# First full kernel for a parallel attention and ternary feed-forward block: five hand-synchronised engine programs, split float32r matmuls, and SBUF and PSUM shared by the two phases

A Trainium2 kernel in raw Bass, reviewed for correctness before it was run.

## The reference

~~~python
import numpy as np
import jax
import jax.numpy as jnp
def _softmax(x, axis=-1):
    return jax.nn.softmax(x, axis=axis)
def _gelu(x):
    return jax.nn.gelu(x, approximate=True)
def _silu(x):
    return jax.nn.silu(x)
def _sigmoid(x):
    return jax.nn.sigmoid(x)
def _layernorm(x, axis=-1, eps=1e-05):
    m = jnp.mean(x, axis=axis, keepdims=True)
    v = jnp.var(x, axis=axis, keepdims=True)
    return (x - m) / jnp.sqrt(v + eps)
def _scatter_add(tgt, idx, src, axis=0):
    return tgt.at[idx].add(src)
def _segment_sum(src, seg, n):
    return jax.ops.segment_sum(src, seg, n)
kernel_name = 'mk_prb_d1_jaxref_r4_ea524c'
def setup_inputs(seed: int=0):
    np.random.seed(seed)
    _w = jnp.asarray
    def _L0_attn_setup():
        import jax, jax.numpy as jnp
        import numpy as np
        B, S, D = (4, 512, 256)
        DK, DV = (256, 256)
        key = jax.random.key(seed)
        ks = jax.random.split(key, 5)
        x = jax.random.normal(ks[0], (B, S, D), dtype=jnp.float32)
        scale = 1.0 / np.sqrt(D)
        Wq = jax.random.normal(ks[1], (D, DK), dtype=jnp.float32) * scale
        Wk = jax.random.normal(ks[2], (D, DK), dtype=jnp.float32) * scale
        Wv = jax.random.normal(ks[3], (D, DV), dtype=jnp.float32) * scale
        Wo = jax.random.normal(ks[4], (DV, DV), dtype=jnp.float32) * (1.0 / np.sqrt(DV))
        return {'x': x, 'Wq': Wq, 'Wk': Wk, 'Wv': Wv, 'Wo': Wo}
    _L0_attn_in = _L0_attn_setup()
    def _L0_ffn_setup():
        import jax, jax.numpy as jnp
        import numpy as np
        D_IN, D_HID = (256, 1024)
        def _ternary(key, shape):
            return jax.random.randint(key, shape, -1, 2).astype(jnp.float32)
        def _tlin(x, w, s):
            return jnp.einsum('bsi,oi->bso', x, w) * s
        key = jax.random.key(seed)
        ks = jax.random.split(key, 12)
        inv = lambda fan: 1.0 / np.sqrt(fan).astype(np.float32)
        return {'x': jax.random.normal(ks[0], (4, 512, D_IN), dtype=jnp.float32), 'w1_w': _ternary(ks[1], (D_HID, D_IN)), 'w1_s': jax.random.uniform(ks[2], (D_HID,), dtype=jnp.float32) * inv(D_IN), 'w2_w': _ternary(ks[3], (D_HID, D_IN)), 'w2_s': jax.random.uniform(ks[4], (D_HID,), dtype=jnp.float32) * inv(D_IN), 'h1_w': _ternary(ks[5], (D_HID, D_HID)), 'h1_s': jax.random.uniform(ks[6], (D_HID,), dtype=jnp.float32) * inv(D_HID), 'h2_w': _ternary(ks[7], (D_HID, D_HID)), 'h2_s': jax.random.uniform(ks[8], (D_HID,), dtype=jnp.float32) * inv(D_HID), 'w3_w': _ternary(ks[9], (D_IN, D_HID)), 'w3_s': jax.random.uniform(ks[10], (D_IN,), dtype=jnp.float32) * inv(D_HID)}
    _L0_ffn_in = _L0_ffn_setup()
    _d = {'L0_attn_x': _L0_attn_in['x'], 'L0_attn_Wq': _L0_attn_in['Wq'], 'L0_attn_Wk': _L0_attn_in['Wk'], 'L0_attn_Wv': _L0_attn_in['Wv'], 'L0_attn_Wo': _L0_attn_in['Wo'], 'L0_ffn_w1_w': _L0_ffn_in['w1_w'], 'L0_ffn_w1_s': _L0_ffn_in['w1_s'], 'L0_ffn_w2_w': _L0_ffn_in['w2_w'], 'L0_ffn_w2_s': _L0_ffn_in['w2_s'], 'L0_ffn_h1_w': _L0_ffn_in['h1_w'], 'L0_ffn_h1_s': _L0_ffn_in['h1_s'], 'L0_ffn_h2_w': _L0_ffn_in['h2_w'], 'L0_ffn_h2_s': _L0_ffn_in['h2_s'], 'L0_ffn_w3_w': _L0_ffn_in['w3_w'], 'L0_ffn_w3_s': _L0_ffn_in['w3_s']}
    _x0 = _d['L0_attn_x']
    _d['L0_attn_x'] = jax.random.normal(jax.random.fold_in(jax.random.key(seed), 1), (2, 2048, 256), dtype=_x0.dtype)
    del _x0
    return _d
def reference(L0_attn_x, L0_attn_Wq, L0_attn_Wk, L0_attn_Wv, L0_attn_Wo, L0_ffn_w1_w, L0_ffn_w1_s, L0_ffn_w2_w, L0_ffn_w2_s, L0_ffn_h1_w, L0_ffn_h1_s, L0_ffn_h2_w, L0_ffn_h2_s, L0_ffn_w3_w, L0_ffn_w3_s):
    def _L0_attn_ref(x, Wq, Wk, Wv, Wo):
        import jax, jax.numpy as jnp
        import numpy as np
        B, S, D = (4, 512, 256)
        DK, DV = (256, 256)
        dim_k = Wq.shape[1]
        q = x @ Wq
        k = x @ Wk
        v = x @ Wv
        scores = jnp.einsum('bsd,btd->bst', q, k)
        m_inf = -jnp.finfo(scores.dtype).max
        causal_mask = jnp.triu(jnp.ones((q.shape[1], q.shape[1]), dtype=bool), k=1)
        scores = jnp.where(causal_mask[None, :, :], m_inf, scores)
        attn = jax.nn.softmax(scores * dim_k ** (-0.5), axis=-1)
        out = jnp.einsum('bst,btv->bsv', attn, v) @ Wo
        return out
    def _L0_ffn_ref(x, w1_w, w1_s, w2_w, w2_s, h1_w, h1_s, h2_w, h2_s, w3_w, w3_s):
        import jax, jax.numpy as jnp
        import numpy as np
        D_IN, D_HID = (256, 1024)
        def _ternary(key, shape):
            return jax.random.randint(key, shape, -1, 2).astype(jnp.float32)
        def _tlin(x, w, s):
            return jnp.einsum('bsi,oi->bso', x, w) * s
        h = jax.nn.silu(_tlin(x, w1_w, w1_s)) * _tlin(x, w2_w, w2_s)
        h = jax.nn.gelu(_tlin(h, h1_w, h1_s), approximate=False)
        h = jax.nn.gelu(_tlin(h, h2_w, h2_s), approximate=False)
        return _tlin(h, w3_w, w3_s)
    x = L0_attn_x
    xn = _layernorm(x, axis=-1)
    x = x + _L0_attn_ref(xn, L0_attn_Wq, L0_attn_Wk, L0_attn_Wv, L0_attn_Wo) + _L0_ffn_ref(xn, L0_ffn_w1_w, L0_ffn_w1_s, L0_ffn_w2_w, L0_ffn_w2_s, L0_ffn_h1_w, L0_ffn_h1_s, L0_ffn_h2_w, L0_ffn_h2_s, L0_ffn_w3_w, L0_ffn_w3_s)
    return x
_drawn_inputs = setup_inputs
def setup_inputs(seed=0):
    import zlib
    import numpy as np
    out = dict(_drawn_inputs(seed))
    spreads = {}
    factors = {}
    for name, (base, spread) in spreads.items():
        noise = np.random.default_rng([zlib.crc32(name.encode()), seed]).standard_normal(out[name].shape)
        drawn = base * np.exp(spread * noise) if base else spread * noise
        out[name] = jnp.asarray(drawn.astype(out[name].dtype))
    for name, factor in factors.items():
        out[name] = (out[name] * factor).astype(out[name].dtype)
    return out
~~~

## The kernel

A first version; none has passed the check yet.

The kernel computes x + causal attention(LN(x)) + feed-forward(LN(x)) in two phases. The attention phase folds Wq·Wkᵀ and Wv·Wo into two 256×256 products. It runs one batch per trip and keeps matmul accuracy by splitting each operand into a float32r high part and a low remainder. The normalised activations and the attention result go to DRAM, and the second phase streams eight 512-row chunks through the gated feed-forward. A run-time test of the weights' low 12 mantissa bits picks float32r or full fp32 for that phase's matmuls.

~~~python
from contextlib import ExitStack
import concourse.bass as bass
from concourse import mybir
F32 = mybir.dt.float32
F32R = mybir.dt.float32r
BF16 = mybir.dt.bfloat16
I32 = mybir.dt.int32
ALU = mybir.AluOpType
ACT = mybir.ActivationFunctionType
X = mybir.AxisListType.X
P = 128
BANK = 512
B, S, D = 2, 2048, 256
HID = 1024
KD = D // P
KH = HID // P
GROUP = BANK
GROUPS = S // GROUP
TILES = S // P
PER = GROUP // P
CHUNKS = B * GROUPS
LN_EPS = 1e-5
MASKED = -3.0e38
LOW_BITS = 0xFFF
MISC_BANKS = (4, 5, 6)
OUT_BANK = 7
PT_SLOTS = 4
RES_SLOTS = 4
W1, W2, H1, H2, W3 = 0, KD * HID, 2 * KD * HID, 2 * KD * HID + KH * HID, 2 * KD * HID + 2 * KH * HID
WCOLS = W3 + KH * D
CHECK = 512
CHECKS = WCOLS // CHECK // B
CHECK_FROM, CHECK_EACH = 8, 3
def pieces(t):
    return t // PER + 1
def width(t, c):
    return BANK if c < t // PER else (t % PER + 1) * P
def piece(t, c=0):
    return sum(pieces(i) for i in range(t)) + c
PIECES = piece(TILES)
def misc_order():
    order = [("xT", 0, 0), ("xT", 0, 1), ("y", 0, 0), ("y", 0, 1), ("v", 0, 0), ("v", 0, 1)]
    for t in range(TILES):
        g = t // PER + 1
        order += [("pT", t, c) for c in range(min(2, pieces(t)))]
        if g < GROUPS and t % PER == 2:
            order += [("xT", g, 0), ("xT", g, 1)]
        if g < GROUPS and t % PER == 3:
            order += [("y", g, 0), ("y", g, 1), ("v", g, 0), ("v", g, 1)]
        order += [("pT", t, c) for c in range(2, pieces(t))]
    return {use: n for n, use in enumerate(order)}
MISC = misc_order()
MISC0 = 2
def misc_bank(use):
    return MISC_BANKS[MISC[use] % len(MISC_BANKS)]
def misc_count(b, use):
    return b * len(MISC) + (MISC0 + MISC[use] + 1)
def build(nc, x, wqT, wkT, wvT, wo, w1T, w2T, h1T, h2T, w3T, s1, s2, sh1, sh2, s3, out):
    xf = x.rearrange("b s d -> (b s) d")
    outf = out.rearrange("b s d -> (b s) d")
    raw = [nc.dram_tensor(f"raw_{n}", w.shape, F32, kind="Internal").ap()
           for n, w in (("w1", w1T), ("w2", w2T), ("h1", h1T), ("h2", h2T), ("w3", w3T))]
    xn_dram = nc.dram_tensor("xn_dram", [CHUNKS * P, 2 * KD * GROUP], F32, kind="Internal").ap()
    res_dram = nc.dram_tensor("res_dram", [B * S, D], F32, kind="Internal").ap()
    with ExitStack() as ctx:
        def sb(name, shape, dt):
            return ctx.enter_context(nc.sbuf_tensor(name, shape, dt))
        def sem(name):
            return ctx.enter_context(nc.semaphore(name))
        weights = sb("weights", [P, WCOLS], F32R)
        XT, VV, YT, PT = 0, 2 * KD * S, 2 * KD * S + 2 * TILES * D, 2 * KD * S + 2 * TILES * D + 2 * KD * GROUP
        REGION = PT + PT_SLOTS * 2 * BANK
        region = sb("region", [P, REGION], F32R)
        xnT = region[:, XT:VV].rearrange("p (g l k n) -> p g l k n", g=GROUPS, l=2, k=KD)
        val = region[:, VV:YT].rearrange("p (t l n) -> p t l n", t=TILES, l=2)
        yT = region[:, YT:PT].rearrange("p (l k n) -> p l k n", l=2, k=KD)
        probsT = region[:, PT:REGION].rearrange("p (s l n) -> p s l n", s=PT_SLOTS, l=2)
        CHUNK_COLS, HID_COLS = 2 * KD * GROUP, 2 * KH * GROUP
        chunk_x = region[:, 0:2 * CHUNK_COLS].rearrange("p (u l k n) -> p u l k n", u=2, l=2, k=KD)
        hidden = [region[:, 2 * CHUNK_COLS + i * HID_COLS:2 * CHUNK_COLS + (i + 1) * HID_COLS]
                  .rearrange("p (k l n) -> p k l n", k=KH, l=2) for i in range(2)]
        proj = sb("proj", [P, 2, 2, KD, D], F32R)
        probs = sb("probs", [P, S], F32)
        attn_w = probs[:, :].rearrange("p (w k n) -> p w k n", w=4, k=KD)
        act_out = probs[:, :].rearrange("p (u n) -> p u n", u=4)
        xs = sb("xs", [P, PER, D], F32)
        gated = xs[:, :, :].rearrange("p r n -> p (r n)").rearrange("p (u n) -> p u n", u=2)
        res = sb("res", [P, RES_SLOTS, D], F32)
        ident = sb("ident", [P, P], F32)
        ident_h = sb("ident_h", [P, P], BF16)
        mask = sb("mask", [P, P], BF16)
        low = sb("low", [P, CHECK], I32)
        low_max = sb("low_max", [P, B * CHECKS], F32)
        low_any = sb("low_any", [P, 1], F32)
        ones = sb("ones", [P, 1], F32)
        inexact = sb("inexact", [1, 1], I32)
        scale_in = sb("scale_in", [P, 2, KH], F32)
        scale_hid = sb("scale_hid", [P, 2, KH], F32)
        scale_out = sb("scale_out", [P, D], F32)
        stats = sb("stats", [P, PER, 6], F32)
        moments = sb("moments", [P, PER, 2], F32)
        ln_tmp = sb("ln_tmp", [P, 3, PER], F32)
        rstd0 = sb("rstd0", [P, PER], F32)
        rstd = sb("rstd", [P, PER], F32)
        piece_max = sb("piece_max", [P, 4], F32)
        neg_max = sb("neg_max", [P, 2], F32)
        piece_sum = sb("piece_sum", [P, 2, 4], F32)
        row_sum = sb("row_sum", [P, 1], F32)
        row_inv = sb("row_inv", [P, 1], F32)
        ps = ctx.enter_context(nc.psum_tensor("ps", [P, 8, BANK], F32))
        attn_w_loaded = sem("attn_w_loaded")
        consts_ready = sem("consts_ready")
        pool_fill = sem("pool_fill")
        scales_loaded = sem("scales_loaded")
        raw_copied = sem("raw_copied")
        weights_loaded = sem("weights_loaded")
        x_loaded = sem("x_loaded")
        stats_done = sem("stats_done")
        moments_done = sem("moments_done")
        log_done = sem("log_done")
        rstd0_done = sem("rstd0_done")
        newton_step = sem("newton_step")
        xn_ready = sem("xn_ready")
        misc_full = sem("misc_full")
        misc_hi = sem("misc_hi")
        misc_empty = sem("misc_empty")
        scores_full = sem("scores_full")
        pieces_max_done = sem("pieces_max_done")
        max_ready = sem("max_ready")
        probs_ready = sem("probs_ready")
        out_full = sem("out_full")
        norm_step = sem("norm_step")
        out_evacuated = sem("out_evacuated")
        res_loaded = [sem(f"res_loaded{i}") for i in range(RES_SLOTS)]
        res_stored = [sem(f"res_stored{i}") for i in range(RES_SLOTS)]
        xn_stored = sem("xn_stored")
        low_masked = sem("low_masked")
        low_reduced = sem("low_reduced")
        low_ready = sem("low_ready")
        low_summed = sem("low_summed")
        inexact_ready = sem("inexact_ready")
        chunk_loaded = [sem(f"chunk_loaded{i}") for i in range(2)]
        res_chunk_loaded = sem("res_chunk_loaded")
        pre_full = sem("pre_full")
        act_done = sem("act_done")
        gate_done = sem("gate_done")
        hi_done = sem("hi_done")
        hid_ready = sem("hid_ready")
        ffn_full = sem("ffn_full")
        ffn_scaled = sem("ffn_scaled")
        out_stored = sem("out_stored")
        block = ctx.enter_context(nc.Block())
        def rows(first, n):
            return bass.ds(first, n)
        def in_range(first, most):
            return nc.s_assert_within(first, 0, most, skip_runtime_bounds_check_because="the branch leaves out the last")
        def group_rows(dram, first):
            return dram[rows(first, GROUP), :].rearrange("(r p) d -> p r d", p=P)
        @block.sync
        def _(sp):
            sp.dma_start(xs[:], group_rows(xf, 0)).then_inc(x_loaded, 16)
            for i, w in enumerate((wqT, wkT, wvT, wo)):
                sp.dma_start(attn_w[:, i], w.rearrange("(k p) n -> p k n", p=P)).then_inc(attn_w_loaded, 16)
            for i, s in enumerate((s1, s2)):
                sp.dma_start(scale_in[:, i], s).then_inc(scales_loaded, 16)
            for i, s in enumerate((sh1, sh2)):
                sp.dma_start(scale_hid[:, i], s).then_inc(scales_loaded, 16)
            sp.dma_start(scale_out[:], s3.partition_broadcast(P)).then_inc(scales_loaded, 16)
            with sp.Fori(0, B) as b:
                def load_res(t):
                    sp.dma_start(res[:, t % RES_SLOTS], xf[rows(b * S + t * P, P), :]
                                 ).then_inc(res_loaded[t % RES_SLOTS], 16)
                def store_xn(g):
                    sp.wait_ge(misc_empty, misc_count(b, ("xT", g, 1)))
                    sp.dma_start(xn_dram[rows(b * (GROUPS * P) + g * P, P), :],
                                 xnT[:, g].rearrange("p l k n -> p (l k n)").bitcast(F32)
                                 ).then_inc(xn_stored, 16)
                for t in range(RES_SLOTS - 1):
                    load_res(t)
                for t in range(TILES):
                    g = t // PER
                    if t % PER == 0:
                        if g + 1 < GROUPS:
                            sp.wait_ge(misc_full, misc_count(b, ("xT", g, 1)))
                            sp.dma_start(xs[:], group_rows(xf, b * S + (g + 1) * GROUP)).then_inc(x_loaded, 16)
                        else:
                            with sp.If(b < B - 1):
                                sp.wait_ge(misc_full, misc_count(b, ("xT", g, 1)))
                                sp.dma_start(xs[:], group_rows(xf, in_range((b + 1) * S, B * S - GROUP))).then_inc(x_loaded, 16)
                        store_xn(g)
                    sp.wait_ge(out_evacuated, b * TILES + t + 2)
                    sp.dma_start(res_dram[rows(b * S + t * P, P), :], res[:, t % RES_SLOTS]
                                 ).then_inc(res_stored[t % RES_SLOTS], 16)
                    n = t + RES_SLOTS - 1
                    if n < TILES:
                        if n >= RES_SLOTS:
                            sp.wait_ge(res_stored[n % RES_SLOTS], b * (16 * PER) + 16 * (n // RES_SLOTS))
                        load_res(n)
                for i in range(RES_SLOTS):
                    sp.wait_ge(res_stored[i], b * (16 * PER) + 16 * PER)
            with sp.Fori(0, CHUNKS // 2) as it:
                for u in range(2):
                    c = it * 2 + u
                    sp.dma_start(res[:], group_rows(res_dram, it * (2 * GROUP) + u * GROUP)
                                 ).then_inc(res_chunk_loaded, 16)
                    with sp.If(it < CHUNKS // 2 - 1):
                        sp.wait_ge(pre_full, c * 32 + 16)
                        sp.dma_start(chunk_x[:, u].rearrange("p l k n -> p (l k n)").bitcast(F32),
                                     xn_dram[rows(in_range(it * (2 * P) + (u + 2) * P, (CHUNKS - 1) * P), P), :]
                                     ).then_inc(chunk_loaded[u], 16)
                    sp.wait_ge(out_evacuated, c * PER + (B * TILES + 1 + PER))
                    sp.dma_start(group_rows(outf, it * (2 * GROUP) + u * GROUP), res[:]).then_inc(out_stored, 16)
                    sp.wait_ge(out_stored, c * 16 + 16)
        @block.gpsimd
        def _(pool):
            pool.memset(ident[:], 0.0).then_inc(pool_fill, 1)
            pool.memset(ident_h[:], 0.0).then_inc(pool_fill, 1)
            pool.memset(mask[:], 0.0).then_inc(pool_fill, 1)
            pool.memset(ones[:], 1.0).then_inc(consts_ready, 1)
            pool.wait_ge(pool_fill, 3)
            for i in (ident, ident_h):
                pool.affine_select(out=i[:], in_=i[:], pattern=[[-1, P]], compare_op=ALU.not_equal, fill=1.0,
                                   base=0, channel_multiplier=1).then_inc(consts_ready, 1)
            pool.affine_select(out=mask[:], in_=mask[:], pattern=[[-1, P]], compare_op=ALU.is_ge, fill=MASKED,
                               base=0, channel_multiplier=1).then_inc(consts_ready, 1)
            pool.wait_ge(x_loaded, 16)
            pool.wait_ge(attn_w_loaded, 64)
            for w, r in zip((w1T, w2T, h1T, h2T, w3T), raw):
                pool.dma_start(r, w).then_inc(raw_copied, 16)
            pool.wait_ge(raw_copied, 16 * len(raw))
            for at, r in zip((W1, W2, H1, H2, W3), raw):
                k = r.shape[0] // P
                pool.dma_start(weights[:, at:at + k * r.shape[1]].bitcast(F32).rearrange("p (k n) -> p k n", k=k),
                               r.rearrange("(k p) n -> p k n", p=P)).then_inc(weights_loaded, 16)
        @block.scalar
        def _(act):
            act.preload_act_table_set("natural_log_exp_and_others")
            for i, scale in enumerate((float(D) ** -0.5, 1.0)):
                act.wait_ge(misc_full, i + 1)
                act.activation(proj[:, i, 0].rearrange("p k n -> p (k n)"), ps[:, MISC_BANKS[i]], ACT.Copy,
                               scale=scale).then_inc(misc_hi, 1)
            with act.Fori(0, B) as b:
                def hi_of(use, dst):
                    act.wait_ge(misc_full, misc_count(b, use))
                    n = dst.shape[-1]
                    act.copy(dst, ps[:, misc_bank(use), 0:n]).then_inc(misc_hi, 1)
                def ln_rstd(g):
                    act.wait_ge(moments_done, b * GROUPS + g + 1)
                    act.activation(ln_tmp[:, 0], moments[:, :, 1], ACT.Ln, bias=LN_EPS).then_inc(log_done, 1)
                    act.wait_ge(log_done, b * GROUPS + g + 1)
                    act.activation(rstd0[:], ln_tmp[:, 0], ACT.Exp, scale=-0.5).then_inc(rstd0_done, 1)
                def hi_xT(g):
                    for k in range(KD):
                        hi_of(("xT", g, k), xnT[:, g, 0, k])
                def hi_proj(g):
                    for m in range(KD):
                        hi_of(("y", g, m), yT[:, 0, m])
                    for h in range(2):
                        use = ("v", g, h)
                        act.wait_ge(misc_full, misc_count(b, use))
                        act.copy(val[:, g * PER + 2 * h:g * PER + 2 * h + 2, 0],
                                 ps[:, misc_bank(use)].rearrange("p (t n) -> p t n", t=2)).then_inc(misc_hi, 1)
                def hi_pT(t, c):
                    n = piece(t, c)
                    if n >= PT_SLOTS:
                        act.wait_ge(out_full, b * PIECES + n - PT_SLOTS + 1)
                    hi_of(("pT", t, c), probsT[:, n % PT_SLOTS, 0, 0:width(t, c)])
                def exp(t):
                    act.wait_ge(max_ready, b * TILES + t + 1)
                    for c in range(pieces(t)):
                        if t and c < pieces(t - 1):
                            act.wait_ge(misc_full, misc_count(b, ("pT", t - 1, c)))
                        n = width(t, c)
                        act.activation(probs[:, c * BANK:c * BANK + n], ps[:, c, 0:n], ACT.Exp,
                                       bias=neg_max[:, t % 2:t % 2 + 1],
                                       accum_out=piece_sum[:, t % 2, c:c + 1]).then_inc(probs_ready, 1)
                ln_rstd(0)
                hi_xT(0)
                hi_proj(0)
                exp(0)
                for t in range(TILES):
                    g = t // PER + 1
                    for c in range(min(2, pieces(t))):
                        hi_pT(t, c)
                    if g < GROUPS and t % PER == 1:
                        ln_rstd(g)
                    if g < GROUPS and t % PER == 2:
                        hi_xT(g)
                    if g < GROUPS and t % PER == 3:
                        hi_proj(g)
                    for c in range(2, pieces(t)):
                        hi_pT(t, c)
                    if t + 1 < TILES:
                        exp(t + 1)
                act.wait_ge(xn_stored, b * (16 * GROUPS) + 16 * GROUPS)
            act.wait_ge(scores_full, B * PIECES)
            for u in range(2):
                act.dma_start(chunk_x[:, u].rearrange("p l k n -> p (l k n)").bitcast(F32),
                              xn_dram[u * P:(u + 1) * P, :]).then_inc(chunk_loaded[u], 16)
            act.wait_ge(scales_loaded, 80)
            with act.Fori(0, CHUNKS // 2) as it:
                for u in range(2):
                    c = it * 2 + u
                    for n in range(3 * KH):
                        if n >= 4:
                            act.wait_ge(hid_ready, c * (3 * KH) + n - 3)
                        layer, j = divmod(n, KH)
                        if layer == 0:
                            act.wait_ge(pre_full, c * 32 + 2 * j + 1)
                            act.activation(act_out[:, n % 4], ps[:, 2 * (j % 2)], ACT.Silu,
                                           scale=scale_in[:, 0, j:j + 1]).then_inc(act_done, 1)
                        else:
                            act.wait_ge(pre_full, c * 32 + (2 + layer - 1) * KH + j + 1)
                            act.activation(act_out[:, n % 4], ps[:, j % 4], ACT.Gelu,
                                           scale=scale_hid[:, layer - 1, j:j + 1]).then_inc(act_done, 1)
        @block.vector
        def _(dve):
            def lo(dst, whole, hi, done):
                return dve.tensor_tensor(dst, whole, hi.bitcast(F32), ALU.subtract).then_inc(done, 1)
            for i, scale in enumerate((float(D) ** -0.5, 1.0)):
                dve.wait_ge(misc_hi, i + 1)
                dve.scalar_tensor_tensor(
                    out=proj[:, i, 1].rearrange("p k n -> p (k n)"), in0=ps[:, MISC_BANKS[i]], scalar=scale,
                    in1=proj[:, i, 0].rearrange("p k n -> p (k n)").bitcast(F32), op0=ALU.mult, op1=ALU.subtract
                ).then_inc(misc_empty, 1)
            dve.memset(row_sum[:], 1.0).then_inc(out_evacuated, 1)
            with dve.Fori(0, B) as b:
                def ln_moments(g):
                    dve.wait_ge(x_loaded, b * (16 * GROUPS) + 16 * (g + 1))
                    for r in range(PER):
                        dve.bn_stats(stats[:, r], xs[:, r]).then_inc(stats_done, 1)
                    for r in range(PER):
                        dve.wait_ge(stats_done, b * S // P + g * PER + r + 1)
                        dve.bn_aggr(moments[:, r], stats[:, r])\
                           .then_inc(moments_done, 1) if r == PER - 1 else dve.bn_aggr(moments[:, r], stats[:, r])
                def ln_apply(g):
                    at = b * (4 * GROUPS) + 4 * g
                    dve.wait_ge(rstd0_done, b * GROUPS + g + 1)
                    dve.tensor_tensor(ln_tmp[:, 1], rstd0[:], rstd0[:], ALU.mult).then_inc(newton_step, 1)
                    dve.wait_ge(newton_step, at + 1)
                    dve.scalar_tensor_tensor(out=ln_tmp[:, 2], in0=moments[:, :, 1], scalar=LN_EPS, in1=ln_tmp[:, 1],
                                             op0=ALU.add, op1=ALU.mult).then_inc(newton_step, 1)
                    dve.wait_ge(newton_step, at + 2)
                    dve.tensor_scalar(ln_tmp[:, 1], ln_tmp[:, 2], -0.5, 1.5, ALU.mult, ALU.add)\
                       .then_inc(newton_step, 1)
                    dve.wait_ge(newton_step, at + 3)
                    dve.tensor_tensor(rstd[:], rstd0[:], ln_tmp[:, 1], ALU.mult).then_inc(newton_step, 1)
                    dve.wait_ge(newton_step, at + 4)
                    for r in range(PER):
                        last = dve.tensor_scalar(xs[:, r], xs[:, r], moments[:, r, 0:1], rstd[:, r:r + 1],
                                                 ALU.subtract, ALU.mult)
                    last.then_inc(xn_ready, 1)
                def lo_of(use, hi, dst):
                    dve.wait_ge(misc_hi, misc_count(b, use))
                    lo(dst, ps[:, misc_bank(use), 0:dst.shape[-1]], hi, misc_empty)
                def lo_xT(g):
                    for k in range(KD):
                        lo_of(("xT", g, k), xnT[:, g, 0, k], xnT[:, g, 1, k])
                def lo_proj(g):
                    for m in range(KD):
                        lo_of(("y", g, m), yT[:, 0, m], yT[:, 1, m])
                    for h in range(2):
                        use = ("v", g, h)
                        two = slice(g * PER + 2 * h, g * PER + 2 * h + 2)
                        dve.wait_ge(misc_hi, misc_count(b, use))
                        lo(val[:, two, 1], ps[:, misc_bank(use)].rearrange("p (t n) -> p t n", t=2),
                           val[:, two, 0], misc_empty)
                def lo_pT(t, c):
                    slot, n = piece(t, c) % PT_SLOTS, width(t, c)
                    lo_of(("pT", t, c), probsT[:, slot, 0, 0:n], probsT[:, slot, 1, 0:n])
                def row_max(t):
                    n = pieces(t)
                    for c in range(n):
                        dve.wait_ge(scores_full, b * PIECES + piece(t, c) + 1)
                        scores = ps[:, c, 0:width(t, c)]
                        if n == 1:
                            dve.tensor_reduce(neg_max[:, t % 2:t % 2 + 1], scores, X, ALU.max, negate=True)\
                               .then_inc(max_ready, 1)
                        else:
                            dve.tensor_reduce(piece_max[:, c:c + 1], scores, X, ALU.max)\
                               .then_inc(pieces_max_done, 1)
                    if n > 1:
                        dve.wait_ge(pieces_max_done, b * (PIECES - PER) + piece(t) - PER + n)
                        dve.tensor_reduce(neg_max[:, t % 2:t % 2 + 1], piece_max[:, 0:n], X, ALU.max, negate=True)\
                           .then_inc(max_ready, 1)
                def check_weights(i):
                    at = b * CHECKS + i
                    dve.wait_ge(weights_loaded, 16 * len(raw))
                    dve.tensor_scalar(low[:], weights[:, rows(b * (CHECKS * CHECK) + i * CHECK, CHECK)].bitcast(I32),
                                      LOW_BITS, None, ALU.bitwise_and).then_inc(low_masked, 1)
                    dve.wait_ge(low_masked, at + 1)
                    dve.tensor_reduce(low_max[:, rows(at, 1)], low[:], X, ALU.max).then_inc(low_reduced, 1)
                def finish(t):
                    n = pieces(t)
                    at = b * (2 * TILES) + 2 * t
                    dve.wait_ge(probs_ready, b * PIECES + piece(t, n))
                    dve.tensor_reduce(row_sum[:], piece_sum[:, t % 2, 0:n], X, ALU.add).then_inc(norm_step, 1)
                    dve.wait_ge(norm_step, at + 1)
                    dve.reciprocal(row_inv[:], row_sum[:]).then_inc(norm_step, 1)
                    dve.wait_ge(norm_step, at + 2)
                    slot = t % RES_SLOTS
                    dve.wait_ge(res_loaded[slot], b * (16 * PER) + 16 * (t // RES_SLOTS + 1))
                    dve.wait_ge(out_full, b * PIECES + piece(t, n))
                    dve.scalar_tensor_tensor(out=res[:, slot], in0=ps[:, OUT_BANK, 0:D], scalar=row_inv[:],
                                             in1=res[:, slot], op0=ALU.mult, op1=ALU.add).then_inc(out_evacuated, 1)
                ln_moments(0)
                ln_apply(0)
                lo_xT(0)
                lo_proj(0)
                row_max(0)
                checked = 0
                for t in range(TILES):
                    g = t // PER + 1
                    for c in range(min(2, pieces(t))):
                        lo_pT(t, c)
                    if g < GROUPS and t % PER == 2:
                        lo_xT(g)
                    if g < GROUPS and t % PER == 3:
                        lo_proj(g)
                    if t + 1 < TILES:
                        row_max(t + 1)
                    for c in range(2, pieces(t)):
                        lo_pT(t, c)
                    if g < GROUPS and t % PER == 0:
                        ln_moments(g)
                    if g < GROUPS and t % PER == 1:
                        ln_apply(g)
                    if t >= CHECK_FROM:
                        for i in range(checked, min(checked + CHECK_EACH, CHECKS)):
                            check_weights(i)
                        checked = min(checked + CHECK_EACH, CHECKS)
                    finish(t)
                assert checked == CHECKS
            dve.wait_ge(low_reduced, B * CHECKS)
            dve.tensor_reduce(low_any[:], low_max[:], X, ALU.max).then_inc(low_ready, 1)
            dve.wait_ge(low_summed, 1)
            dve.tensor_copy(inexact[:], ps[0:1, MISC_BANKS[0], 0:1]).then_inc(inexact_ready, 1)
            dve.wait_ge(scales_loaded, 80)
            with dve.Fori(0, CHUNKS // 2) as it:
                for u in range(2):
                    c = it * 2 + u
                    for n in range(3 * KH):
                        layer, j = divmod(n, KH)
                        dst = hidden[(u + layer) % 2][:, j]
                        whole = act_out[:, n % 4]
                        dve.wait_ge(act_done, c * (3 * KH) + n + 1)
                        if layer == 0:
                            dve.wait_ge(pre_full, c * 32 + 2 * j + 2)
                            dve.scalar_tensor_tensor(out=gated[:, j % 2], in0=ps[:, 2 * (j % 2) + 1],
                                                     scalar=scale_in[:, 1, j:j + 1], in1=whole,
                                                     op0=ALU.mult, op1=ALU.mult).then_inc(gate_done, 1)
                            whole = gated[:, j % 2]
                            dve.wait_ge(gate_done, c * KH + j + 1)
                        dve.tensor_copy(dst[:, 0], whole).then_inc(hi_done, 1)
                        dve.wait_ge(hi_done, c * (3 * KH) + n + 1)
                        lo(dst[:, 1], whole, dst[:, 0], hid_ready)
                    dve.wait_ge(res_chunk_loaded, c * 16 + 16)
                    for r in range(PER):
                        dve.wait_ge(ffn_full, c * PER + r + 1)
                        dve.tensor_tensor(gated[:, r % 2, 0:D], ps[:, 4 + r, 0:D], scale_out[:], ALU.mult)\
                           .then_inc(ffn_scaled, 1)
                        dve.wait_ge(ffn_scaled, c * PER + r + 1)
                        dve.tensor_tensor(res[:, r], res[:, r], gated[:, r % 2, 0:D], ALU.add)\
                           .then_inc(out_evacuated, 1)
        @block.tensor
        def _(pe):
            pe.wait_ge(attn_w_loaded, 64)
            for i, (lhs, rhs) in enumerate(((0, 1), (2, 3))):
                for m in range(KD):
                    for k in range(KD):
                        mm = pe.matmul(ps[:, MISC_BANKS[i], m * D:(m + 1) * D], attn_w[:, lhs, k, m * P:(m + 1) * P],
                                       attn_w[:, rhs, k], start=(k == 0), stop=(k == KD - 1))
                mm.then_inc(misc_full, 1)
            pe.wait_ge(consts_ready, 4)
            PARTS = ((0, 0), (0, 1), (1, 0))
            def split_product(dst, lhs, rhs, start=True, stop=True):
                for k in range(KD):
                    for n, (p, q) in enumerate(PARTS):
                        mm = pe.matmul(dst, lhs(p, k), rhs(q, k), start=start and k == 0 and n == 0,
                                       stop=stop and k == KD - 1 and n == len(PARTS) - 1)
                return mm
            with pe.Fori(0, B) as b:
                def take_bank(use):
                    n = MISC[use]
                    pe.wait_ge(misc_empty, b * len(MISC) + MISC0 + max(0, n - len(MISC_BANKS) + 1))
                    return ps[:, misc_bank(use)]
                def transpose_x(g):
                    pe.wait_ge(xn_ready, b * GROUPS + g + 1)
                    for k in range(KD):
                        bank = take_bank(("xT", g, k))
                        for r in range(PER):
                            mm = pe.transpose(bank[:, r * P:(r + 1) * P], xs[:, r, k * P:(k + 1) * P], ident[:])
                        mm.then_inc(misc_full, 1)
                def project(g):
                    pe.wait_ge(misc_empty, misc_count(b, ("xT", g, KD - 1)))
                    for m in range(KD):
                        split_product(take_bank(("y", g, m)), lambda p, k: proj[:, 0, p, k, m * P:(m + 1) * P],
                                      lambda q, k: xnT[:, g, q, k]).then_inc(misc_full, 1)
                    for h in range(2):
                        bank = take_bank(("v", g, h))
                        for i in range(2):
                            r = 2 * h + i
                            mm = split_product(bank[:, i * D:(i + 1) * D],
                                               lambda p, k: xnT[:, g, p, k, r * P:(r + 1) * P],
                                               lambda q, k: proj[:, 1, q, k])
                        mm.then_inc(misc_full, 1)
                def score(t):
                    g, r = divmod(t, PER)
                    if r == 0:
                        pe.wait_ge(misc_empty, misc_count(b, ("y", g, KD - 1)))
                    for c in range(pieces(t)):
                        if t and c < pieces(t - 1):
                            pe.wait_ge(probs_ready, b * PIECES + piece(t - 1, c) + 1)
                        n = width(t, c)
                        mm = split_product(ps[:, c, 0:n], lambda p, k: yT[:, p, k, r * P:(r + 1) * P],
                                           lambda q, k: xnT[:, c, q, k, 0:n], stop=c < g)
                        if c == g:
                            mm = pe.matmul(ps[:, c, r * P:(r + 1) * P], ident_h[:], mask[:], start=False, stop=True)
                        mm.then_inc(scores_full, 1)
                def transpose_probs(t, c):
                    pe.wait_ge(probs_ready, b * PIECES + piece(t, c) + 1)
                    bank = take_bank(("pT", t, c))
                    for i in range(width(t, c) // P):
                        mm = pe.transpose(bank[:, i * P:(i + 1) * P],
                                          probs[:, c * BANK + i * P:c * BANK + (i + 1) * P], ident[:])
                    mm.then_inc(misc_full, 1)
                def attend(t, c):
                    if c == 0:
                        pe.wait_ge(out_evacuated, b * TILES + t + 1)
                    pe.wait_ge(misc_empty, misc_count(b, ("pT", t, c)))
                    slot, n = piece(t, c) % PT_SLOTS, width(t, c) // P
                    for i in range(n):
                        for j, (p, q) in enumerate(PARTS):
                            mm = pe.matmul(ps[:, OUT_BANK, 0:D], probsT[:, slot, p, i * P:(i + 1) * P],
                                           val[:, c * PER + i, q], start=(c == 0 and i == 0 and j == 0),
                                           stop=(c == pieces(t) - 1 and i == n - 1 and j == len(PARTS) - 1))
                    mm.then_inc(out_full, 1)
                transpose_x(0)
                project(0)
                score(0)
                for t in range(TILES):
                    g, n = t // PER + 1, pieces(t)
                    for c in range(min(2, n)):
                        transpose_probs(t, c)
                    if g < GROUPS and t % PER == 2:
                        transpose_x(g)
                    if g < GROUPS and t % PER == 3:
                        project(g)
                    if t + 1 < TILES:
                        score(t + 1)
                    for c in range(n):
                        if c + 2 < n:
                            transpose_probs(t, c + 2)
                        attend(t, c)
            pe.wait_ge(low_ready, 1)
            pe.matmul(ps[0:1, MISC_BANKS[0], 0:1], low_any[:], ones[:], start=True, stop=True).then_inc(low_summed, 1)
            pe.wait_ge(inexact_ready, 1)
            some_low = pe.value_load(inexact[0:1, 0:1])
            def feed_forward(view):
                def layer_tile(dst, at, j, src, ks, ready=None):
                    for k in range(ks):
                        if ready is not None:
                            pe.wait_ge(hid_ready, ready + k + 1)
                        for p in range(2):
                            mm = pe.matmul(dst, view(weights[:, at + k * HID + j * P:at + k * HID + (j + 1) * P]),
                                           view(src(p, k)), start=(k == 0 and p == 0),
                                           stop=(k == ks - 1 and p == 1))
                    mm.then_inc(pre_full, 1)
                with pe.Fori(0, CHUNKS // 2) as it:
                    for u in range(2):
                        c = it * 2 + u
                        pe.wait_ge(chunk_loaded[u], it * 16 + 16)
                        for j in range(KH):
                            if j >= 2:
                                pe.wait_ge(gate_done, c * KH + j - 1)
                            for i, at in enumerate((W1, W2)):
                                layer_tile(ps[:, 2 * (j % 2) + i], at, j, lambda p, k: chunk_x[:, u, p, k], KD)
                        for layer, at in ((1, H1), (2, H2)):
                            src = hidden[(u + layer + 1) % 2]
                            for j in range(KH):
                                if layer == 1 and j < 4:
                                    pe.wait_ge(gate_done, c * KH + KH - 1 + j // 2)
                                else:
                                    pe.wait_ge(act_done, c * (3 * KH) + layer * KH + j - 3)
                                layer_tile(ps[:, j % 4], at, j, lambda p, k: src[:, k, p], KH,
                                           c * (3 * KH) + (layer - 1) * KH if j == 0 else None)
                        src = hidden[u]
                        pe.wait_ge(out_evacuated, c * PER + (B * TILES + 1))
                        for k in range(KH):
                            pe.wait_ge(hid_ready, c * (3 * KH) + 2 * KH + k + 1)
                            for r in range(PER):
                                for p in range(2):
                                    mm = pe.matmul(ps[:, 4 + r, 0:D], view(src[:, k, p, r * P:(r + 1) * P]),
                                                   view(weights[:, W3 + k * D:W3 + (k + 1) * D]),
                                                   start=(k == 0 and p == 0), stop=(k == KH - 1 and p == 1))
                                if k == KH - 1:
                                    mm.then_inc(ffn_full, 1)
            with pe.If(some_low == 0):
                feed_forward(lambda a: a)
            with pe.Else():
                feed_forward(lambda a: a.bitcast(F32))
_NAMES = ("L0_attn_x", "L0_attn_Wq", "L0_attn_Wk", "L0_attn_Wv", "L0_attn_Wo", "L0_ffn_w1_w", "L0_ffn_w2_w",
          "L0_ffn_h1_w", "L0_ffn_h2_w", "L0_ffn_w3_w", "L0_ffn_w1_s", "L0_ffn_w2_s", "L0_ffn_h1_s", "L0_ffn_h2_s",
          "L0_ffn_w3_s")
def kernel(**inputs):
    import numpy as np
    import concourse.bacc as bacc
    from concourse.bass_utils import run_bass_kernel_spmd
    nc = bacc.Bacc("TRN2", target_bir_lowering=False, num_devices=1)
    arrays, args = {}, []
    for name in _NAMES:
        a = np.asarray(inputs[name])
        if name[-3:] in ("_Wq", "_Wk", "_Wv") or name.endswith("_w"):
            a = a.T
        elif name.endswith("_s") and a.size == HID:
            a = a.reshape(KH, P).T
        a = np.ascontiguousarray(a)
        arrays[f"in_{name}"] = a
        args.append(nc.dram_tensor(f"in_{name}", a.shape, mybir.dt.from_np(a.dtype), kind="ExternalInput").ap())
    out = nc.dram_tensor("out_0", (B, S, D), F32, kind="ExternalOutput").ap()
    build(nc, *args, out)
    r = run_bass_kernel_spmd(nc, [arrays], core_ids=[0])
    return r.results[0]["out_0"]
~~~

## The check

The check is the build for the chip, then a run in the instruction-level simulator with its race detector on. The run must end, and the outputs must be finite and agree with the reference within bounds. The ways it can end:

A. it passes
B. a data race: two accesses to the same memory (SBUF, PSUM or DRAM) that nothing orders, a PSUM bank conflict among them
C. a semaphore race: a wait that different increments can meet, or an increment or clear that is not ordered with a wait and can change what the wait sees
D. deadlock or hang: instructions wait on each other for ever, whether the build finds the cycle, the simulator stops, or the run times out
E. NaN or inf turns up in an output or on the way
F. wrong values: finite, but they differ from the reference by more than the check allows
G. a read of memory that was never written or still holds another tile's data, or an access out of bounds
H. the build refuses the kernel: no space, an operand or instruction that the hardware rules do not allow, or a check of the builder such as low-precision accumulation
I. the chip stops the program with an error

## The review, before the run

**Space.** `weights` and `region` are 22528 fp32 columns each, 88 KiB apiece. All SBUF tensors together come to about 209,500 bytes per partition, under the about 212,800 usable. In the second phase `chunk_x` and both `hidden` buffers end at column 20480 of `region`. PSUM is split into banks 0–3 for scores, 4–6 for misc and 7 for output.

**Misc ring.** One batch has 64 uses: 40 probability pieces and 24 projection or transpose uses. The orders on PE, ACT and DVE all match `misc_order()`. `take_bank` waits for `MISC0 + max(0, n - 2)`, which is exactly the release of use n−3. At b=1 the first three uses wait for all 66 earlier releases. DVE reads a bank only after `misc_hi`, so ACT and DVE never share one.

**Scores and softmax.** `score(t)` reuses bank c only after `probs_ready` of tile t−1, piece c. `exp` overwrites `probs` only after `misc_full` of the matching transpose. The slots `neg_max[t % 2]` and `piece_sum[t % 2]` are released through max_ready, scores_full and DVE order. `pieces_max_done` gains 36 per batch, and its wait uses `PIECES - PER` = 36.

**probsT and output bank.** ACT waits on `out_full` for piece n−4, which always belongs to an earlier tile, so no cycle forms. The `row_sum` memset gives `out_evacuated` a base of 1. The waits t+1 (PE) and t+2 (SP) agree with that base.

**xs, xnT, yT, val.** The next `xs` load waits for `misc_full` of that group's last transpose. ACT waits for all four `xn_stored` of a batch before the next batch writes `xnT`. `yT` is rewritten only after `misc_full` of a projection that follows the last score reading it. `x_loaded` reaches 80 for batch 1, as `ln_moments(0)` expects.

**DMA semaphores.** `res_loaded` and `res_stored` are per slot, and each store is awaited before its slot is loaded again. `raw_copied`, `weights_loaded` and `scales_loaded` are awaited at their full 80. `chunk_loaded[u]` is raised first by ACT's DMA. SP raises it later, only after PE has consumed that load and raised `pre_full`.

**Feed-forward counts.** `pre_full` gains 32 per chunk, `act_done` and `hid_ready` 24, `gate_done` 8. Layer 1 tiles 0–1 wait for gate 7, which frees banks 0 and 1; tiles 2–3 wait for gate 8. Later tiles wait `layer*KH + j - 3`, exactly the tile four earlier. PE's final layer waits for every `hid_ready`, which frees banks 0–3, `act_out` and the `hidden` buffers. `out_evacuated` at `c*PER + 33` frees banks 4–7.

**Phase change.** `chunk_x` lands on `xnT` after all 80 `scores_full` and all `xn_stored`. `hidden`, `act_out` and `gated` overwrite attention data only behind `pre_full`, which follows all attention work in PE order. SP's reads of `xn_dram` are ordered through ACT's wait, `chunk_loaded` and `pre_full`.

**Same-engine hazards.** Each dependent DVE or ACT read has its own wait, for example norm_step, newton_step, low_masked, hi_done, gate_done, log_done. `low` and `row_inv` are overwritten in plain DVE order, which is only write-after-read.

**Numerics.** The mask value -3e38 is finite in bf16, and the exp of it is 0. The mask matmul accumulates onto columns that the score product has just written. The reciprocal square root gets one Newton step. Only the low·low products are dropped. Ternary weights have zero low bits, so the float32r branch is exact for them. The check covers 44 × 512 = 22528 columns.

**Least trusted.** The builder's acceptance is the main doubt:
- `weights` and `chunk_x` are filled by DMA through `.bitcast(F32)` and then read as float32r operands. The bounce through Internal DRAM looks made for a rounding rule.
- `bias=LN_EPS` is passed as an immediate. The Trainium skill page "ScalarE: Activation LUTs" allows immediate biases.
- `b * S // P` needs floor division on a loop value.
- `pe.Else()` and `pe.value_load` must exist in this form.

None of these contradicts the notes. No count or ordering fault was found.

A 0.58, B 0.07, C 0.03, D 0.04, E 0.02, F 0.06, G 0.03, H 0.16, I 0.01

Forecast: A

## The result

The version failed with a data race.

~~~text
RaceCondition: Single-core race (core 0)
WRITE(low) without proper synchronization with prior op READ(low) which is DVE instruction #142, but this WRITE is only synchronized with DVE instructions through #141.
Prior Instruction I-1835 : DVE TensorReduce out=[dt.float32@low_max_set:R[DVE_tmp_1838][[44, 128], [1, 1]]] in=[dt.int32@low_set:[[512, 128], [1, 512]]] op=AluOpType.max axis=AxisListType.X  update:S[low_reduced]++1
Current Instruction I-1841 : DVE TensorScalarPtr out=[dt.int32@low_set:[[512, 128], [1, 512]]] in=[dt.int32@weights_set:R[DVE_tmp_1846][[22528, 128], [1, 512]], 4095] op0=AluOpType.bitwise_and reverse0=False op1=AluOpType.bypass reverse1=False apply_transpose=False is_tensor_scalar_addr=False is_scalar_tensor_tensor=False is_tensor_tensor_scan=False negate_second_output=False  update:S[low_masked]++1
~~~

## The repair

A later version passed the same check. Against the failing version:

~~~diff
--- before.py
+++ after.py
@@ -98,8 +98,11 @@
         scale_hid = sb("scale_hid", [P, 2, KH], F32)
         scale_out = sb("scale_out", [P, D], F32)
         stats = sb("stats", [P, PER, 6], F32)
-        moments = sb("moments", [P, PER, 2], F32)
-        ln_tmp = sb("ln_tmp", [P, 3, PER], F32)
+        halves = sb("halves", [P, 4, PER], F32)
+        mean = sb("mean", [P, PER], F32)
+        d_var = sb("d_var", [P, PER], F32)
+        log_var = sb("log_var", [P, PER], F32)
+        newton = sb("newton", [P, 3, PER], F32)
         rstd0 = sb("rstd0", [P, PER], F32)
         rstd = sb("rstd", [P, PER], F32)
         piece_max = sb("piece_max", [P, 4], F32)
@@ -116,6 +119,7 @@
         weights_loaded = sem("weights_loaded")
         x_loaded = sem("x_loaded")
         stats_done = sem("stats_done")
+        moment_step = sem("moment_step")
         moments_done = sem("moments_done")
         log_done = sem("log_done")
         rstd0_done = sem("rstd0_done")
@@ -166,17 +170,16 @@
             for i, s in enumerate((sh1, sh2)):
                 sp.dma_start(scale_hid[:, i], s).then_inc(scales_loaded, 16)
             sp.dma_start(scale_out[:], s3.partition_broadcast(P)).then_inc(scales_loaded, 16)
+            def load_res(first, t):
+                sp.dma_start(res[:, t % RES_SLOTS], xf[rows(first + t * P, P), :]).then_inc(res_loaded[t % RES_SLOTS], 16)
+            for t in range(RES_SLOTS - 1):
+                load_res(0, t)
             with sp.Fori(0, B) as b:
-                def load_res(t):
-                    sp.dma_start(res[:, t % RES_SLOTS], xf[rows(b * S + t * P, P), :]
-                                 ).then_inc(res_loaded[t % RES_SLOTS], 16)
                 def store_xn(g):
                     sp.wait_ge(misc_empty, misc_count(b, ("xT", g, 1)))
                     sp.dma_start(xn_dram[rows(b * (GROUPS * P) + g * P, P), :],
                                  xnT[:, g].rearrange("p l k n -> p (l k n)").bitcast(F32)
                                  ).then_inc(xn_stored, 16)
-                for t in range(RES_SLOTS - 1):
-                    load_res(t)
                 for t in range(TILES):
                     g = t // PER
                     if t % PER == 0:
@@ -186,7 +189,8 @@
                         else:
                             with sp.If(b < B - 1):
                                 sp.wait_ge(misc_full, misc_count(b, ("xT", g, 1)))
-                                sp.dma_start(xs[:], group_rows(xf, in_range((b + 1) * S, B * S - GROUP))).then_inc(x_loaded, 16)
+                                sp.dma_start(xs[:], group_rows(xf, in_range((b + 1) * S, (B - 1) * S))
+                                             ).then_inc(x_loaded, 16)
                         store_xn(g)
                     sp.wait_ge(out_evacuated, b * TILES + t + 2)
                     sp.dma_start(res_dram[rows(b * S + t * P, P), :], res[:, t % RES_SLOTS]
@@ -195,14 +199,19 @@
                     if n < TILES:
                         if n >= RES_SLOTS:
                             sp.wait_ge(res_stored[n % RES_SLOTS], b * (16 * PER) + 16 * (n // RES_SLOTS))
-                        load_res(n)
-                for i in range(RES_SLOTS):
-                    sp.wait_ge(res_stored[i], b * (16 * PER) + 16 * PER)
+                        load_res(b * S, n)
+                with sp.If(b < B - 1):
+                    for t in range(RES_SLOTS - 1):
+                        sp.wait_ge(res_stored[t], b * (16 * PER) + 16 * PER)
+                        load_res(in_range((b + 1) * S, (B - 1) * S), t)
+            def load_res_chunk(first):
+                sp.dma_start(res[:], group_rows(res_dram, first)).then_inc(res_chunk_loaded, 16)
+            for i in range(RES_SLOTS):
+                sp.wait_ge(res_stored[i], B * PER * 16)
+            load_res_chunk(0)
             with sp.Fori(0, CHUNKS // 2) as it:
                 for u in range(2):
                     c = it * 2 + u
-                    sp.dma_start(res[:], group_rows(res_dram, it * (2 * GROUP) + u * GROUP)
-                                 ).then_inc(res_chunk_loaded, 16)
                     with sp.If(it < CHUNKS // 2 - 1):
                         sp.wait_ge(pre_full, c * 32 + 16)
                         sp.dma_start(chunk_x[:, u].rearrange("p l k n -> p (l k n)").bitcast(F32),
@@ -210,7 +219,14 @@
                                      ).then_inc(chunk_loaded[u], 16)
                     sp.wait_ge(out_evacuated, c * PER + (B * TILES + 1 + PER))
                     sp.dma_start(group_rows(outf, it * (2 * GROUP) + u * GROUP), res[:]).then_inc(out_stored, 16)
-                    sp.wait_ge(out_stored, c * 16 + 16)
+                    if u == 0:
+                        sp.wait_ge(out_stored, c * 16 + 16)
+                        load_res_chunk(it * (2 * GROUP) + GROUP)
+                    else:
+                        with sp.If(it < CHUNKS // 2 - 1):
+                            sp.wait_ge(out_stored, c * 16 + 16)
+                            load_res_chunk(in_range((it + 1) * (2 * GROUP), (CHUNKS - 2) * GROUP))
+            sp.wait_ge(out_stored, CHUNKS * 16)
         @block.gpsimd
         def _(pool):
             pool.memset(ident[:], 0.0).then_inc(pool_fill, 1)
@@ -246,9 +262,9 @@
                     act.copy(dst, ps[:, misc_bank(use), 0:n]).then_inc(misc_hi, 1)
                 def ln_rstd(g):
                     act.wait_ge(moments_done, b * GROUPS + g + 1)
-                    act.activation(ln_tmp[:, 0], moments[:, :, 1], ACT.Ln, bias=LN_EPS).then_inc(log_done, 1)
+                    act.activation(log_var[:], d_var[:], ACT.Ln, scale=1.0 / D, bias=LN_EPS).then_inc(log_done, 1)
                     act.wait_ge(log_done, b * GROUPS + g + 1)
-                    act.activation(rstd0[:], ln_tmp[:, 0], ACT.Exp, scale=-0.5).then_inc(rstd0_done, 1)
+                    act.activation(rstd0[:], log_var[:], ACT.Exp, scale=-0.5).then_inc(rstd0_done, 1)
                 def hi_xT(g):
                     for k in range(KD):
                         hi_of(("xT", g, k), xnT[:, g, 0, k])
@@ -328,26 +344,34 @@
                 def ln_moments(g):
                     dve.wait_ge(x_loaded, b * (16 * GROUPS) + 16 * (g + 1))
                     for r in range(PER):
-                        dve.bn_stats(stats[:, r], xs[:, r]).then_inc(stats_done, 1)
+                        last = dve.bn_stats(stats[:, r], xs[:, r])
+                    last.then_inc(stats_done, 1)
+                    at = b * (2 * GROUPS) + 2 * g
+                    dve.wait_ge(stats_done, b * GROUPS + g + 1)
+                    dve.tensor_tensor(halves[:, 0], stats[:, :, 1], stats[:, :, 4], ALU.add)
+                    dve.tensor_tensor(halves[:, 1], stats[:, :, 1], stats[:, :, 4], ALU.subtract)
+                    dve.tensor_tensor(halves[:, 2], stats[:, :, 2], stats[:, :, 5], ALU.add).then_inc(moment_step, 1)
+                    dve.wait_ge(moment_step, at + 1)
+                    dve.tensor_scalar(mean[:], halves[:, 0], 0.5, None, ALU.mult)
+                    dve.tensor_tensor(halves[:, 3], halves[:, 1], halves[:, 1], ALU.mult).then_inc(moment_step, 1)
+                    dve.wait_ge(moment_step, at + 2)
+                    dve.scalar_tensor_tensor(out=d_var[:], in0=halves[:, 3], scalar=D / 4, in1=halves[:, 2],
+                                             op0=ALU.mult, op1=ALU.add).then_inc(moments_done, 1)
+                def ln_apply(g):
+                    at = b * (3 * GROUPS) + 3 * g
+                    dve.wait_ge(rstd0_done, b * GROUPS + g + 1)
+                    dve.tensor_tensor(newton[:, 0], rstd0[:], rstd0[:], ALU.mult)
+                    dve.tensor_scalar(newton[:, 1], d_var[:], 1.0 / D, LN_EPS, ALU.mult, ALU.add)\
+                       .then_inc(newton_step, 1)
+                    dve.wait_ge(newton_step, at + 1)
+                    dve.scalar_tensor_tensor(out=newton[:, 2], in0=newton[:, 0], scalar=-0.5, in1=newton[:, 1],
+                                             op0=ALU.mult, op1=ALU.mult).then_inc(newton_step, 1)
+                    dve.wait_ge(newton_step, at + 2)
+                    dve.scalar_tensor_tensor(out=rstd[:], in0=newton[:, 2], scalar=1.5, in1=rstd0[:],
+                                             op0=ALU.add, op1=ALU.mult).then_inc(newton_step, 1)
+                    dve.wait_ge(newton_step, at + 3)
                     for r in range(PER):
-                        dve.wait_ge(stats_done, b * S // P + g * PER + r + 1)
-                        dve.bn_aggr(moments[:, r], stats[:, r])\
-                           .then_inc(moments_done, 1) if r == PER - 1 else dve.bn_aggr(moments[:, r], stats[:, r])
-                def ln_apply(g):
-                    at = b * (4 * GROUPS) + 4 * g
-                    dve.wait_ge(rstd0_done, b * GROUPS + g + 1)
-                    dve.tensor_tensor(ln_tmp[:, 1], rstd0[:], rstd0[:], ALU.mult).then_inc(newton_step, 1)
-                    dve.wait_ge(newton_step, at + 1)
-                    dve.scalar_tensor_tensor(out=ln_tmp[:, 2], in0=moments[:, :, 1], scalar=LN_EPS, in1=ln_tmp[:, 1],
-                                             op0=ALU.add, op1=ALU.mult).then_inc(newton_step, 1)
-                    dve.wait_ge(newton_step, at + 2)
-                    dve.tensor_scalar(ln_tmp[:, 1], ln_tmp[:, 2], -0.5, 1.5, ALU.mult, ALU.add)\
-                       .then_inc(newton_step, 1)
-                    dve.wait_ge(newton_step, at + 3)
-                    dve.tensor_tensor(rstd[:], rstd0[:], ln_tmp[:, 1], ALU.mult).then_inc(newton_step, 1)
-                    dve.wait_ge(newton_step, at + 4)
-                    for r in range(PER):
-                        last = dve.tensor_scalar(xs[:, r], xs[:, r], moments[:, r, 0:1], rstd[:, r:r + 1],
+                        last = dve.tensor_scalar(xs[:, r], xs[:, r], mean[:, r:r + 1], rstd[:, r:r + 1],
                                                  ALU.subtract, ALU.mult)
                     last.then_inc(xn_ready, 1)
                 def lo_of(use, hi, dst):
@@ -385,7 +409,10 @@
                            .then_inc(max_ready, 1)
                 def check_weights(i):
                     at = b * CHECKS + i
-                    dve.wait_ge(weights_loaded, 16 * len(raw))
+                    if i == 0:
+                        dve.wait_ge(weights_loaded, 16 * len(raw))
+                    else:
+                        dve.wait_ge(low_reduced, at)
                     dve.tensor_scalar(low[:], weights[:, rows(b * (CHECKS * CHECK) + i * CHECK, CHECK)].bitcast(I32),
                                       LOW_BITS, None, ALU.bitwise_and).then_inc(low_masked, 1)
                     dve.wait_ge(low_masked, at + 1)
~~~

## Which parts matter

Each of these was run through the same check:

- only the part of the repair at lines 178 to 189 (from `for t in range(RES_SLOTS - 1):`) of the failing version: deadlocked ("DeadlockException: Deadlock detected! / simulate(): machine quiescent with 5 timeline(s) still parked — deadlock: /   core 0 I-1451: parked on SemWait { wait: SyncWait { sync_type: semaphore, id: 123, ant_name: Some("res_loaded0"), wait_mode: sem_ge_reg, wait_value: None, wait_reg: Some("DVE_tmp_1324") }, receive_overhead_ns: 11 }")

## Why

The fault is in `check_weights`. Its scratch tile `low` is a single buffer, filled and drained once per call:

- `dve.tensor_scalar(low[:], ...)` writes it and raises `low_masked`.
- `dve.wait_ge(low_masked, at + 1)` orders that write before the read.
- `dve.tensor_reduce(low_max[:, rows(at, 1)], low[:], X, ALU.max)` reads it and raises `low_reduced`.

The next call begins with `dve.wait_ge(weights_loaded, 16 * len(raw))`, which is already met, and then writes `low` again. No wait on `low_reduced` stands between the reduce and that write. The only wait on `low_reduced` is after the loop, `dve.wait_ge(low_reduced, B * CHECKS)`.

The message fits this exactly. The reader is DVE instruction #142, and the writer is synchronised only through #141. Counting DVE instructions from one:

- 3 stand before the loop.
- 23 run from `ln_moments(0)` to `row_max(0)`, which makes 26.
- Tiles 0 to 7 add 13, 13, 7, 11, 16, 16, 10 and 13, which makes 125.
- Tile 8 of batch 0 then runs 2 `lo_pT`, 4 for `row_max(9)`, 1 more `lo_pT` and 8 for `ln_moments(3)`, which makes 140.

So #141 is the mask of check 0 and #142 is its reduce. The flagged write is the mask of check 1 in the same tile. The last DVE completion waited for is `low_masked` from #141, so nothing covers #142.

The same counting shows why other scratch tiles were not reported. `row_inv` is rewritten in the next `finish` only after `dve.wait_ge(norm_step, at + 1)`. That signal comes from a DVE instruction issued after the last read of `row_inv`. By #142 it had been rewritten seven times without complaint. Between tiles, the `norm_step` waits in `finish(t)` likewise cover the last reduce of `low`. `CHECK_EACH` is 3, so the uncovered pairs are the back-to-back calls inside one tile.

The repair that removes the fault is the hunk in `check_weights`. For every `i` but 0 it waits with `dve.wait_ge(low_reduced, at)`. With `at = b * CHECKS + i`, that is the number of reduces issued before this mask, so the wait includes the immediately preceding reader. The first check of a batch keeps the `weights_loaded` wait. In batch 1 the last reduce of batch 0 is covered by the waits in `finish(15)`. This is a real ordering and not only something that quiets the checker.

The other hunks do not touch `low`:

- `bn_aggr` is replaced by explicit half-moment arithmetic.
- The Newton step is rewritten with one wait fewer.
- The first `res` loads of each phase move ahead of its loop, and the last `out_stored` wait moves after the loop.

The one partial run was the SP hunk at lines 178 to 189 alone, and it deadlocked. It removes the first three `load_res` calls from the loop without the hunk that hoists them. In code order DVE reaches `finish(0)` and waits on `res_loaded[0]`. SP at tile 0 waits for `out_evacuated` to reach 2, which only that `finish(0)` raises. Slot 0 would first be loaded at tile 1. That run stopped before tile 8, so it says nothing about the race.

The smallest repair supported is the `check_weights` hunk alone, not run. The failing run stopped at its first report, so it does not show whether a later fault existed that another hunk removes.

## On a chip

Nothing shown settles whether the overwrite could reach elements before the reduce had read them: the Trainium skill page "VectorE: DVE Perf Modes" measures stale same-engine reads after writes and says a next op that is not held may start early, but it gives no write-after-read measurement. With these inputs the output would not change even then, because by the code the weights are -1, 0 or 1, so every masked value in `low` is 0; with weights that have low mantissa bits, `low_max` could be wrong and the float32r branch wrongly chosen.

## The review in hindsight

The review looked at the right line and dismissed it: "`low` and `row_inv` are overwritten in plain DVE order, which is only write-after-read." It assumed that a write after a read on the same engine needs no wait. B got 0.07 and the forecast was A.

It also put two different cases together. `row_inv` is safe because `dve.wait_ge(norm_step, at + 1)` waits on an instruction issued after its last reader. `low` has no such wait: between the reduce and the next mask in the same tile there is only the `weights_loaded` wait, which is already met. Listing `low_masked` among the closed hazards covered the mask before the reduce, not the reduce before the next mask.

The code showed this before any run. `low_reduced` is raised in every check and waited on once, after the loop. With `CHECK_EACH` at 3, `check_weights` runs back to back with nothing else between calls.

The doubt about the builder was misplaced. The run got past the build, and the repaired version keeps the bitcast loads, the immediate bias, `pe.Else()` and `pe.value_load`.

## What to carry to other kernels

In hand-synchronised code, treat a scratch tile that one engine fills and drains repeatedly as two hazards: the write before the read, and the read before the next write. The race detector refused the second on one engine's own queue when no completion at or after the reader had been waited for. For each rewrite, find the latest signal already awaited from a compute instruction of that engine and compare its position with the last reader on that engine. A semaphore raised on every trip but waited on only after the loop is a quick sign that the reuse may be unprotected.
